# A change to a kernel

A Trainium2 kernel in raw Bass. Each change is traced through the code before it is run; then its result is given, and at the end why.

## The inputs

From the reference program:

~~~python
kernel_name = 'mk_hybrid_d1_jaxref_r8_e87bd2'
~~~

The reference program's inputs, by name, type and shape:

~~~text
L0_attn_a_hidden_state: float32 [1, 1024, 512]
L0_attn_a_wq: float32 [512, 512]
L0_attn_a_bq: float32 [512]
L0_attn_a_wk: float32 [512, 128]
L0_attn_a_bk: float32 [128]
L0_attn_a_wv: float32 [512, 128]
L0_attn_a_bv: float32 [128]
L0_attn_a_wo: float32 [512, 512]
L0_attn_a_bo: float32 [512]
L0_attn_b_scales_q: float32 [4, 4096]
L0_attn_b_scales_k: float32 [4, 1024]
L0_attn_b_scales_v: float32 [4, 1024]
L0_attn_b_scales_o: float32 [32, 512]
L0_attn_b_qw_q: int32 [512, 4096]
L0_attn_b_qw_k: int32 [512, 1024]
L0_attn_b_qw_v: int32 [512, 1024]
L0_attn_b_qw_o: int32 [4096, 512]
L0_ffn_W_base: float32 [512, 512]
L0_ffn_b_base: float32 [512]
L0_ffn_W_router: float32 [8, 512]
L0_ffn_A: float32 [8, 16, 512]
L0_ffn_B: float32 [8, 512, 16]
~~~

## The kernel

This version passes the check below. Parts that the changes do not touch are left out, as marked.

~~~python
from contextlib import ExitStack
import numpy as np
import concourse.bass as bass
from concourse import mybir
P = 128
S = 1024
D = 512
T = S // P
KC = D // P
HALF = S // 2
NH = 32
G = 8
R = NH // G
HD = D // NH
K_PART = (0, 0, 1, 0, 1, 2)
Q_PART = (0, 1, 0, 2, 1, 0)
STACK = HD * len(K_PART)
NEG = 3
KT = S // P
MM = R * (HALF // P) * 2
PTS = 4
VW = 32
BW = R * P + 2 * P
BH = R + 1
SC_B = float(P) ** -0.5
ZERO = 8.0
NE = 8
RANK = 16
# ... lines 29 to 36 stand in the diff
ALU = mybir.AluOpType
ACT = mybir.ActivationFunctionType
AX = mybir.AxisListType
ds = bass.ds
def build(nc, x_d, wq_d, bq_d, wk_d, bk_d, wv_d, bv_d, wo_d, bo_d,
# ... lines 42 to 46 left out
    with ExitStack() as ctx:
        def sb(name, shape, dt=F32):
            return ctx.enter_context(nc.sbuf_tensor(name, shape, dt))
        def sem(name):
            return ctx.enter_context(nc.semaphore(name))
        x = sb("x", [P, T, D])
# ... lines 53 to 74 stand in the diff
            xT = scoped(mem, "xT", [P, KC, S])
            proj = scoped(mem, "proj", [P, 4 * S])
            wq = proj[:, 0:KC * D].rearrange("p (k n) -> p k n", k=KC)
            wkv = proj[:, KC * D:KC * (D + 2 * P)].rearrange("p (k n) -> p k n", k=KC)
            q32 = proj[:, 3 * S:4 * S]
# ... lines 80 to 82 left out
            parts = pieces[:, S:4 * S].bitcast(BF16).rearrange("p (b c n) -> p b c n", b=2, c=3)
# ... lines 84 to 92 left out
            rc = scoped(mem, "rc", [P, 4, R])
            bqk = scoped(mem, "bqk", [P, 8])
            bv = scoped(mem, "bv", [P, P])
            bo = scoped(mem, "bo", [P, D])
# ... lines 97 to 126 stand in the diff
        s_wo = sem("s_wo")
        s_cst = sem("s_cst")
# ... lines 129 to 147 left out
        s_we = sem("s_we")
# ... lines 149 to 163 left out
        s_xb = sem("s_xb")
# ... lines 165 to 170 left out
        s_fy = sem("s_fy")
        s_fx = sem("s_fx")
        s_dve = sem("s_dve")
        s_nat = [sem(f"s_nat{b}") for b in range(T // 2)]
        s_out = sem("s_out")
        s_tab = sem("s_tab")
        s_wl = [sem(f"s_wl{c}") for c in range(KC + R)]
        s_wh = sem("s_wh")
        s_wlp = sem("s_wlp")
        s_wld = sem("s_wld")
        s_xl = sem("s_xl")
        s_dq = sem("s_dq")
        s_pj = sem("s_pj")
        s_rope = sem("s_rope")
        s_rpa = sem("s_rpa")
        s_vb = sem("s_vb")
# ... lines 187 to 200 stand in the diff
        s_ql = sem("s_qk_lo")
        s_op = sem("s_op")
# ... lines 203 to 219 stand in the diff
            for t in range(T):
                sp.dma_start(xnat[:, t, :], x_nat[t]).then_inc(s_x[t], 16)
                if t == 0:
                    sp.dma_start(ident[:], ident_d).then_inc(s_cst, 16)
            sp.dma_start(wkv[:, :, 0:P], wk_d.rearrange("(k p) n -> p k n", p=P)).then_inc(s_wqkv, 16)
            sp.dma_start(bqk[:, 0:4], bq_d.rearrange("(j p) -> p j", p=P), allow_slow_non_contiguous=True).then_inc(s_wqkv, 16)
            sp.dma_start(bqk[:, 4:5], bk_d.rearrange("(j p) -> p j", p=P), allow_slow_non_contiguous=True).then_inc(s_wqkv, 16)
# ... lines 227 to 232 stand in the diff
                sp.wait_ge(s_p3, n + 1)
                sp.dma_start(scratch[n].rearrange("c p n -> p c n"), parts[:, n % 2]).then_inc(s_scr[n], 16)
                sp.wait_ge(s_scr[n], 16)
                for b in range(len(K_PART)):
                    rows = slice(HD * b, HD * b + HD)
                    dst, part = (ks[rows], K_PART[b]) if j == 4 else (qs[rows, 8 * j:8 * j + 8, :], Q_PART[b])
# ... lines 239 to 247 left out
            sp.dma_start(wo, wo_d.rearrange("(k p) n -> p k n", p=P)).then_inc(s_wo, 16)
            sp.wait_ge(s_wt, KC + 3)
# ... lines 250 to 263 stand in the diff
                                     s_d[c:c + 1, ds(g * w, w)].rearrange("o n -> (o n)").partition_broadcast(P)).then_inc(s_wl[c], 16)
                else:
                    h = c - KC
                    sp.dma_start(sto[:, h, :].bitcast(I32), qo_d[ds(g * (R * P) + h * P, P), :]).then_inc(s_wl[c], 16)
                    sp.dma_start(scale[:, c % 2, 0:D],
                                 so_d[ds(g * R + h, 1), :].rearrange("o n -> (o n)").partition_broadcast(P)).then_inc(s_wl[c], 16)
            load_chunk(0, 0)
            load_chunk(0, 1)
            for t in range(T):
# ... lines 273 to 275 left out
                if t % 2:
                    sp.wait_ge(s_fx, t + 1)
                    for n in (t - 1, t):
                        for f in range(2):
# ... lines 280 to 292 stand in the diff
            sp.wait_ge(s_out, 16 * T)
        @block.gpsimd
        def _(pool):
            pool.iota(iota8i[:], pattern=[[1, NE]], base=0, channel_multiplier=0).then_inc(s_set, 1)
# ... lines 297 to 306 left out
            for t in range(T):
                pool.tensor_tensor(x[:, t, :], x[:, t, :], bo[:], ALU.add).then_inc(s_xb, 1)
            pool.wait_ge(s_vx, 2)
            pool.tensor_copy(vcur[:], vx[:, :, 0, :]).then_inc(s_vc, 1)
# ... lines 311 to 339 stand in the diff
                dst = xT if dst is None else dst
                act.wait_ge(s_st, phase + 1)
# ... lines 342 to 392 left out
            def high_parts(g, c):
                act.wait_ge(s_dq, g * 8 + c + 1)
                if c < KC:
                    nc.scalar.activation(wh[:, c, :], stq[:, c, :], ACT.Copy).then_inc(s_wh, 1)
                else:
                    nc.scalar.activation(woh[:, c - KC, :], sto[:, c - KC, :], ACT.Copy).then_inc(s_wh, 1)
            def mixture(q):
                for t in range(T):
                    i = T * q + t
                    act.wait_ge(s_fd, i + 1)
                    nc.scalar.activation(rts[:, t % 2, 1:2], rts[:, t % 2, 0:1], ACT.Exp).then_inc(s_fe, 1)
                    act.wait_ge(s_ft, i + 1)
                    nc.scalar.activation(hidT[:, t % 2, :], ps[:, 6, 0:P], ACT.Copy).then_inc(s_fc, 1)
                    if q == 0 and t < KC:
                        high_parts(0, t)
            mixture(0)
            norm(2, xTh)
            def values(v, par, t):
                act.wait_ge(s_pj, v + 1)
                nc.scalar.activation(vh[:, v_slot(t, par), :], ps[:, 7, P:2 * P], ACT.Copy).then_inc(s_vb, 1)
            def turned(v, t):
# ... lines 414 to 477 stand in the diff
        def _(dve):
            links = [0]
            def link(ins):
                ins.then_inc(s_dve, 1)
                links[0] += 1
                dve.wait_ge(s_dve, links[0])
            def norm(phase, src, ready, low=None):
                for t in range(T):
                    ready(t)
                    ins = nc.vector.bn_stats(stats[:, t, :], src[:, t, :])
# ... lines 488 to 523 left out
            for c in range(2):
                dve.wait_ge(s_v, c + 1)
                nc.vector.tensor_tensor(
                    vx[:, 4 * c:4 * c + 4, :, 0:HD],
                    ps[:, 6 + c, :].rearrange("p (t g d) -> p t g d", t=4, g=G),
                    bv[:].rearrange("p (t g d) -> p t g d", t=1, g=G).broadcast_to([P, 4, G, HD]),
# ... lines 530 to 546 stand in the diff
                    i = u * MM + k
                    dve.wait_ge(s_mm, i + 1)
                    nc.vector.tensor_reduce(mx[:, f, k // 2, k % 2:k % 2 + 1], ps[:, k % 2, :], AX.X, ALU.max).then_inc(s_mx, 1)
            def negate(u, f, first=False):
# ... lines 551 to 620 left out
            def dequantise(g, c):
                if c < KC:
                    dve.wait_ge(s_wl[c], g * 96 + 96)
                    w, sc = stq[:, c, :], scale[:, c % 2, :]
                else:
                    dve.wait_ge(s_wl[c], g * 32 + 32)
                    w, sc = sto[:, c - KC, :], scale[:, c % 2, 0:D]
                nc.vector.scalar_tensor_tensor(w, w.bitcast(I32), -ZERO, sc, ALU.add, ALU.mult).then_inc(s_dq, 1)
            def mixture(q, buf):
                def add(t):
                    i = T * q + t
                    dve.wait_ge(s_fy, i + 1)
                    dve.wait_ge(s_xb, T * (q + 1) + t + 1)
                    nc.vector.tensor_tensor(buf[:, t, :], buf[:, t, :], ps[:, 4 + t % 2, :], ALU.add).then_inc(s_fx, 1)
# ... lines 635 to 641 left out
            mixture(0, x)
            def low_tokens(t):
                dve.wait_ge(s_xt, 2 * T + t + 1)
                c = slice(t * P, (t + 1) * P)
# ... lines 646 to 677 stand in the diff
                                               qTh[:].rearrange("p h n -> p (h n)").bitcast(F32), ALU.mult,
                                               ALU.subtract).then_inc(s_ql, 1)
                c = slice(t * P, (t + 1) * P)
                nc.vector.tensor_tensor(kTl[:, c], ps[:, 7, 0:P], kTh[:, c].bitcast(F32), ALU.subtract).then_inc(s_ql, 1)
            def output_low(g, c):
                dve.wait_ge(s_wh, g * 8 + KC + c + 1)
                nc.vector.tensor_tensor(wol[:, c, :], sto[:, c, :], woh[:, c, :].bitcast(F32),
                                        ALU.subtract).then_inc(s_wld, 1)
# ... lines 686 to 753 stand in the diff
        @block.tensor
        def _(pe):
            mm = nc.tensor.matmul
            def norm(phase):
                for t in range(T):
# ... lines 759 to 762 left out
                    for k in range(KC):
                        ins = nc.tensor.transpose(ps[:, i % 2, k * P:(k + 1) * P], xh[:, t % 2, k * P:(k + 1) * P], ident[:])
# ... lines 765 to 893 left out
            for i in range(T):
# ... lines 895 to 897 left out
                for c in range(4):
                    ins = mm(ps[:, i % 2, :], oall[:, 4 * f + c, b * P:(b + 1) * P], wo[:, c, :],
# ... lines 900 to 918 stand in the diff
                    ins.then_inc(s_fh, 1)
# ... lines 920 to 931 stand in the diff
                    mm(out, lh, rh, start=(start and i == 0), stop=False)
# ... lines 933 to 947 stand in the diff
                    dst = ps[:, 6, h * P:(h + 1) * P] if h < R else ps[:, 7, 0:P]
# ... lines 949 to 1031 stand in the diff
        'L0_attn_b_qw_o', 'L0_ffn_W_base', 'L0_ffn_b_base', 'L0_ffn_W_router', 'L0_ffn_A', 'L0_ffn_B']
def constants():
# ... lines 1034 to 1036 left out
    cos = np.concatenate([np.cos(ang), np.cos(ang)], axis=1).astype(f)
    sin = np.concatenate([-np.sin(ang), np.sin(ang)], axis=1).astype(f)
    mask = np.where(np.tril(np.ones((P, P), bool)), 0.0, -3e38).astype(f)
    return {"ident": np.eye(P, dtype=f), "cos": cos, "sin": sin, "mask": mask}
def kernel(**inputs):
# ... lines 1042 to 1045 left out
    for name, a in [(n, inputs[n]) for n in _INS] + list(constants().items()):
        a = np.ascontiguousarray(a)
        arrays[f"in_{name}_dram"] = a
        args.append(nc.dram_tensor(f"in_{name}_dram", a.shape, mybir.dt.from_np(a.dtype), kind="ExternalInput").ap())
    args.append(nc.dram_tensor("out_0_dram", (1, S, D), F32, kind="ExternalOutput").ap())
# ... lines 1051 to 1053 left out
~~~

## The check

Each version is built for the chip and then run in the instruction-level simulator with its race detector on. The run must end, and the outputs must be finite and agree with the reference within bounds. A version can fail by a data race, a semaphore race, a deadlock, NaN or inf, wrong values, a read of memory that it has not written, or a refusal by the build. The simulator fills memory that was never written with NaN and refuses most reads of bytes that still belong to an earlier tile.

## Change 1, to the kernel above

~~~diff
--- before.py
+++ after.py
@@ -29,8 +29,13 @@
 ER = NE * RANK
 SCALING = 2.0
 EPS = 1e-5
+PSCALE = 2.0 ** 15
+FW = KC * D + KC * NE + KC * ER + 2 * D
+PSLOT = (0, 1, 2, 0)
+HALF_D = P // 2
 F32 = mybir.dt.float32
 F32R = mybir.dt.float32r
+F16 = mybir.dt.float16
 BF16 = mybir.dt.bfloat16
 I32 = mybir.dt.int32
 U32 = mybir.dt.uint32
@@ -53,22 +58,29 @@
         xnat = sb("xnat", [P, T, D])
         ident = sb("ident", [P, P])
         identb = sb("identb", [P, P], BF16)
-        wbT = sb("wbT", [P, KC, D])
-        wrT = sb("wrT", [P, KC, NE])
-        aT = sb("aT", [P, KC, ER])
-        bT = sb("bT", [P, D])
-        bb = sb("bb", [P, D])
-        xh = sb("xh", [P, 2, D])
+        fw = sb("fw", [P, FW])
+        tmp = sb("tmp", [P, 2 * D + 2 * ER])
+        xh = tmp[:, 0:2 * D].rearrange("p (b n) -> p b n", b=2)
+        hid = tmp[:, 2 * D:2 * D + 2 * ER].rearrange("p (b n) -> p b n", b=2)
         stats = sb("stats", [P, T, 6])
         mv = sb("mv", [P, T, 2])
         nrm = sb("nrm", [P, 6, T])
-        hid = sb("hid", [P, 2, ER])
         hidT = sb("hidT", [P, 2, P])
         iota8 = sb("iota8", [P, NE])
         iota8i = sb("iota8i", [P, NE], I32)
         rt8 = sb("rt8", [P, 2, 2, NE])
         rti = sb("rti", [P, 2, NE], U32)
         rts = sb("rts", [P, 2, 8])
+        svT = sb("svT", [P, KC, G])
+        sgv = sb("sgv", [P, 3, G])
+        def ffn_weights(block):
+            parts, at = [], 0
+            for n in (KC * D, KC * NE, KC * ER, D, D):
+                parts.append(block[:, at:at + n])
+                at += n
+            wbT_, wrT_, aT_ = (w.rearrange("p (k n) -> p k n", k=KC) for w in parts[0:3])
+            return wbT_, wrT_, aT_, parts[3], parts[4]
+        wbT, wrT, aT, bT, bb = ffn_weights(fw[:])
         def scoped(mem, name, shape, dt=F32):
             return mem.enter_context(nc.sbuf_tensor(name, shape, dt))
         with ExitStack() as mem:
@@ -97,30 +109,37 @@
         wo = xT[:, 0:2, :].rearrange("p a (b n) -> p (a b) n", b=2)
         raw = x[:, 0:KC, :]
         with ExitStack() as mem:
-            pTh, pTl = (scoped(mem, f"pT{c}", [P, PTS, R * P], F32R) for c in "hl")
             xTh, xTl = (scoped(mem, f"xT{c}", [P, KC, S], F32R) for c in "hl")
             wh, wl = (scoped(mem, f"w{c}", [P, KC, BW], F32R) for c in "hl")
             woh, wol = (scoped(mem, f"wo{c}", [P, R, D], F32R) for c in "hl")
-            stq = scoped(mem, "stq", [P, KC, BW])
-            sto = scoped(mem, "sto", [P, R, D])
+            st = scoped(mem, "st", [P, KC * BW + R * D])
             scale = scoped(mem, "scale", [P, 2, BW])
             qTh, qTl = (scoped(mem, f"qT{c}", [P, R, P], F32R) for c in "hl")
             kTh, kTl = (scoped(mem, f"kT{c}", [P, S], F32R) for c in "hl")
-            vh, vl = (scoped(mem, f"v{c}", [P, T + 1, P], F32R) for c in "hl")
+            vh, vl = (scoped(mem, f"v{c}", [P, T + 2, P], F16) for c in "hl")
             cTh, cTl = (scoped(mem, f"cT{c}", [P, R, P], F32R) for c in "hl")
-            rc1 = scoped(mem, "rc1", [P, BH * P])
-            rc2 = scoped(mem, "rc2", [P, BH * P])
-            cos = scoped(mem, "cosines", [P, T, P])
-            sin = scoped(mem, "sines", [P, T, P])
+            cos = scoped(mem, "cosines", [P, T, HALF_D])
             mask = scoped(mem, "mask", [P, P], BF16)
             nmb = scoped(mem, "nmb", [P, R])
             den = scoped(mem, "den", [P, R])
             rden = scoped(mem, "rden", [P, R])
+            hl = scoped(mem, "hl", [P, R, 2 * S], F16)
+            hlT1 = scoped(mem, "hlT1", [P, R, 2 * T, P], F16)
+        stq = st[:, 0:KC * BW].rearrange("p (k n) -> p k n", k=KC)
+        sto = st[:, KC * BW:].rearrange("p (h n) -> p h n", h=R)
+        hlT0 = fw[:, 0:R * (T - 1) * P].bitcast(F16).rearrange("p (h b n) -> p h b n", h=R, b=2 * (T - 1))
+        hlT = (hlT0, hlT1)
+        late = ffn_weights(st[:, 0:FW])
+        rc1, rc2 = tmp[:, 0:BH * P], tmp[:, BH * P:2 * BH * P]
+        mask32 = hl[:, 0, 0:2 * P].bitcast(F32)
         pr = x[:].rearrange("p (h b) n -> p h (b n)", h=R)
+        sin = pr[:, R - 1, :].rearrange("p (t n) -> p t n", t=T)
         def v_slot(t, par):
-            return t if t else T * par
+            return t if t > 1 else t + T * par
         ps = ctx.enter_context(nc.psum_tensor("ps", [P, 8, 512], F32))
         scratch = nc.dram_tensor("scratch", (5, 3, P, S), BF16, kind="Internal").ap()
+        fw_d = nc.dram_tensor("fw_d", (P, FW), F32, kind="Internal").ap()
+        sv_n = nc.dram_tensor("sv_n", (KC, G * P), F32, kind="Internal").ap()
         s_x = [sem(f"s_x{t}") for t in range(T)]
         s_wqkv = sem("s_wqkv")
         s_xr = sem("s_xr")
@@ -187,14 +206,18 @@
         s_qkT = sem("s_qkT")
         s_qke = sem("s_qke")
         s_sc = sem("s_sc")
-        s_pd = sem("s_pd")
         s_nb = sem("s_nb")
         s_eb = sem("s_eb")
+        s_dn = sem("s_dn")
         s_rd = sem("s_rd")
-        s_pn = sem("s_pn")
-        s_pt = sem("s_pt")
-        s_ph = sem("s_ph")
-        s_pl = sem("s_pl")
+        s_hi = sem("s_p_hi")
+        s_lo = sem("s_p_lo")
+        s_tp = [sem(f"s_turned{h}") for h in range(R)]
+        s_sv = sem("s_sv")
+        s_svn = sem("s_svn")
+        s_svs = sem("s_svs")
+        s_fws = sem("s_fws")
+        s_fw2 = sem("s_fw2")
         s_pvb = sem("s_pvb")
         s_ch_b = sem("s_ctx_hi")
         s_cx = sem("s_ctx_lo")
@@ -203,17 +226,22 @@
         s_xo = sem("s_xo")
         def flat(bank, n):
             return ps[:, bank:bank + 2, :].rearrange("p b n -> p (b n)")[:, 0:n]
-        CHUNKS = {0: (), 1: (), 2: (), 3: (0,), 4: (1, 2), 5: (3, 4), 6: (5, 6), 7: (7,)}
-        PT_PER_G = sum(t + 1 for t in range(T))
-        PT_BANK = (5, 1, 3, 4)
-        HALVED = (1, 2)
-        SHORT = 4
-        LATE_VALUES = 3
-        TURN = 4
-        def key_tile(g, t, kt):
-            return g * PT_PER_G + t * (t + 1) // 2 + kt
-        def after(g, par, t):
-            return (g, par, t + 1) if t < T - 1 else (g + 1, 1 - par, 0)
+        CHUNKS = {4: (0, 1), 5: (2, 3), 6: (4, 5), 7: (6, 7)}
+        LOADS = {2: (0, 1), 4: (2, 3), 5: (4, 5), 6: (6, 7)}
+        def before(g, t, k):
+            return (g, t - k) if t >= k else (g - 1, t - k + T)
+        def after(g, t):
+            return (g, t + 1) if t < T - 1 else (g + 1, 0)
+        def exists(g, t):
+            return not (isinstance(g, int) and g < 0)
+        def steps(step, eng):
+            for g, t in [(0, t) for t in range(T)] + [(1, 0), (1, 1)]:
+                step(g, t, g % 2)
+            with eng.Fori(0, G // 2 - 1) as gg:
+                for g, t in [(0, t) for t in range(2, T)] + [(1, t) for t in range(T)] + [(2, 0), (2, 1)]:
+                    step(gg * 2 + (g + 1), t, (g + 1) % 2)
+            for t in range(2, T):
+                step(G - 1, t, (G - 1) % 2)
         block = ctx.enter_context(nc.Block())
         @block.sync
         def _(sp):
@@ -227,6 +255,7 @@
             sp.dma_start(wq, wq_d.rearrange("(k p) n -> p k n", p=P)).then_inc(s_wqkv, 16)
             sp.dma_start(wkv[:, :, P:], wv_d.rearrange("(k p) n -> p k n", p=P)).then_inc(s_wqkv, 16)
             sp.dma_start(bv[:], bv_d.partition_broadcast(P)).then_inc(s_wqkv, 16)
+            sp.dma_start(svT[:], sv_d.rearrange("c (g p) -> p c g", p=P), allow_slow_non_contiguous=True).then_inc(s_sv, 16)
             sp.dma_start(raw, wb_d.rearrange("(t p) d -> p t d", p=P)).then_inc(s_raw, 16)
             for n, j in enumerate((4, 0, 1, 2, 3)):
                 sp.wait_ge(s_p2, n + 1)
@@ -250,14 +279,19 @@
             for b in range(T // 2):
                 sp.dma_start(x[:, 2 * b:2 * b + 2, :], x_il[:, b]).then_inc(s_xr, 16)
             sp.dma_start(bo[:], bo_d.partition_broadcast(P)).then_inc(s_xr, 16)
-            sp.dma_start(bb[:], bb_d.partition_broadcast(P)).then_inc(s_xr, 16)
+            sp.dma_start(bb, bb_d.partition_broadcast(P)).then_inc(s_xr, 16)
+            sp.wait_ge(s_svn, 3)
+            sp.dma_start(sv_n.rearrange("c (g p) -> p c g", p=P), svT[:], allow_slow_non_contiguous=True).then_inc(s_svs, 16)
+            sp.wait_ge(s_xr, 16 * 6)
+            sp.wait_ge(s_we, KC + 3)
+            sp.dma_start(fw_d, fw[:]).then_inc(s_fws, 16)
+            sp.wait_ge(s_svs, 16)
             sp.wait_ge(s_xa, T)
-            sp.dma_start(cos[:], cos_d.rearrange("(t p) d -> p t d", p=P)).then_inc(s_tab, 16)
-            sp.dma_start(sin[:], sin_d.rearrange("(t p) d -> p t d", p=P)).then_inc(s_tab, 16)
-            sp.dma_start(rc2[:, 0:P], mask_d).then_inc(s_tab, 16)
+            sp.dma_start(cos[:], cos_d[:, 0:HALF_D].rearrange("(t p) d -> p t d", p=P)).then_inc(s_tab, 16)
+            sp.dma_start(mask32, mask_d).then_inc(s_tab, 16)
             def load_chunk(g, c):
                 if c < KC:
-                    for c0, w, w_d, s_d in ((0, R * P, qq_d, sq_d), (R * P, P, qk_d, sk_d), (R * P + P, P, qv_d, sv_d)):
+                    for c0, w, w_d, s_d in ((0, R * P, qq_d, sq_d), (R * P, P, qk_d, sk_d), (R * P + P, P, qv_d, sv_n)):
                         sp.dma_start(stq[:, c, c0:c0 + w].bitcast(I32),
                                      w_d[c * P:(c + 1) * P, ds(g * w, w)]).then_inc(s_wl[c], 16)
                         sp.dma_start(scale[:, c % 2, c0:c0 + w],
@@ -280,13 +314,35 @@
                             sp.dma_start(xnat[f:P:2, n, :],
                                          x[HALF // 8 * (n % 2):HALF // 8 * (n % 2) + HALF // 8, 2 * (t // 2) + f, :]
                                          ).then_inc(s_nat[t // 2], 16)
-            with sp.Fori(0, G - 1) as g:
-                for c in range(KC + R):
-                    if c < 2:
-                        sp.wait_ge(s_wld, g * R + 1)
-                    else:
-                        sp.wait_ge(s_dq, g * 8 + 8 + c - 1)
-                    load_chunk(g + 1, c)
+            sp.wait_ge(s_nat[T // 2 - 1], 64)
+            sp.dma_start(sin, sin_d.rearrange("(t p) d -> p t d", p=P)).then_inc(s_tab, 16)
+            def hold(what, count):
+                count = sp.to_reg(count)
+                sp.wait_ge(s_tab, 48)
+                sp.wait_ge(what, count)
+            def step(g, t, par):
+                u = g * T + t
+                for h in range(R):
+                    hold(s_lo, u * R + h + 1)
+                    if h == 0 and exists(*before(g, t, 2)):
+                        hold(s_pvb, u - 1)
+                    sp.dma_start_transpose(hlT[t % 2][:, h, 0:2 * (t + 1), :],
+                                           hl[:, h, 0:2 * (t + 1) * P]).then_inc(s_tp[h], 16)
+                    if h == 1 and not (isinstance(g, int) and g == G - 1):
+                        for c in LOADS.get(t, ()):
+                            if c < 2:
+                                hold(s_wlp, g * KC + KC)
+                                hold(s_dq, g * 8 + 8)
+                            else:
+                                hold(s_dq, g * 8 + 8 + c - 1)
+                            if c == KC:
+                                hold(s_wld, g * R + R)
+                            load_chunk(g + 1, c)
+            steps(step, sp)
+            sp.wait_ge(s_wld, G * R)
+            sp.wait_ge(s_wlp, G * KC)
+            sp.wait_ge(s_fws, 16)
+            sp.dma_start(st[:, 0:FW], fw_d).then_inc(s_fw2, 16)
             for t in range(T):
                 sp.wait_ge(s_fx, T + t + 1)
                 sp.dma_start(out_nat[t], xnat[:, t, :]).then_inc(s_out, 16)
@@ -311,29 +367,28 @@
             with pool.Fori(1, G) as g:
                 pool.wait_ge(s_pv, g * (2 * KT))
                 pool.tensor_copy(vcur[:], vx[:, :, ds(g, 1), :].rearrange("p t g w -> p t (g w)")).then_inc(s_vc, 1)
-            def add_base_bias(buf, phase):
+            def add_base_bias(buf, phase, bias):
                 for t in range(T):
                     pool.wait_ge(s_xh, T * phase + t + 1)
-                    pool.tensor_tensor(buf[:, t, :], buf[:, t, :], bb[:], ALU.add).then_inc(s_xb, 1)
-            add_base_bias(x, 1)
+                    pool.tensor_tensor(buf[:, t, :], buf[:, t, :], bias, ALU.add).then_inc(s_xb, 1)
+            add_base_bias(x, 1, bb)
             def rope_add(v):
                 pool.wait_ge(s_rope, v * 4 + 4)
-                pool.tensor_tensor(rc1[:], rc1[:], rc2[:], ALU.add).then_inc(s_rpa, 1)
+                pool.tensor_tensor(rc1, rc1, rc2, ALU.add).then_inc(s_rpa, 1)
             def low_parts(g):
                 for c in range(KC):
                     pool.wait_ge(s_wh, g * 8 + c + 1)
                     pool.tensor_tensor(wl[:, c, :], stq[:, c, :], wh[:, c, :].bitcast(F32), ALU.subtract).then_inc(s_wlp, 1)
-            def group(g, last):
-                for t in range(T - 1 if last else T):
+            def step(g, t, par):
+                if not (isinstance(g, int) and g == G - 1 and t == T - 1):
                     rope_add(g * T + t + 1)
-                    if t == T - 2 and not last:
-                        low_parts(g + 1)
+                if t == T - 2 and not (isinstance(g, int) and g == G - 1):
+                    low_parts(g + 1)
             low_parts(0)
             rope_add(0)
-            with pool.Fori(0, G - 1) as g:
-                group(g, False)
-            group(G - 1, True)
-            add_base_bias(xnat, 3)
+            steps(step, pool)
+            pool.wait_ge(s_fw2, 16)
+            add_base_bias(xnat, 3, late[4])
         @block.scalar
         def _(act):
             def norm(phase, dst=None):
@@ -414,64 +469,64 @@
                 act.wait_ge(s_qkT, v + 1)
                 nc.scalar.activation(qTh[:].rearrange("p h n -> p (h n)"), ps[:, 6, :], ACT.Copy, scale=SC_B).then_inc(s_qke, 1)
                 nc.scalar.activation(kTh[:, t * P:(t + 1) * P], ps[:, 7, 0:P], ACT.Copy).then_inc(s_qke, 1)
-            def front(g, par, t, last):
+            def context_high(g, t):
+                u = g * T + t
+                act.wait_ge(s_svn, 3)
+                act.wait_ge(s_pvb, u + 1)
+                nc.scalar.activation(cTh[:].rearrange("p h n -> p (h n)"), ps[:, 5, :], ACT.Copy,
+                                     scale=sgv[:, 2, ds(g, 1)]).then_inc(s_ch_b, 1)
+            def step(g, t, par):
                 u = g * T + t
                 n = (t + 1) * P
+                last = isinstance(g, int) and g == G - 1
+                end = last and t == T - 1
+                g2, t2 = after(g, t)
                 def exponentials(h):
                     act.wait_ge(s_nb, u * R + h + 1)
-                    nc.scalar.activation(pr[:, h, 0:n], flat(2 * (h % 2), n), ACT.Exp, bias=nmb[:, h:h + 1],
+                    nc.scalar.activation(pr[:, PSLOT[h], 0:n], flat(2 * (h % 2), n), ACT.Exp, bias=nmb[:, h:h + 1],
                                          accum_out=den[:, h:h + 1]).then_inc(s_eb, 1)
-                def weigh(h):
-                    act.wait_ge(s_rd, u * R + h + 1)
-                    nc.scalar.activation(pr[:, h, 0:n], pr[:, h, 0:n], ACT.Copy, scale=rden[:, h:h + 1]).then_inc(s_pn, 1)
+                def high(h):
+                    if h % 2 == 0:
+                        act.wait_ge(s_rd, u * 2 + h // 2 + 1)
+                    if exists(*before(g, t, 1)):
+                        act.wait_ge(s_tp[h], u * 16)
+                    nc.scalar.activation(hl[:, h, 0:n], pr[:, PSLOT[h], 0:n], ACT.Copy,
+                                         scale=rden[:, h:h + 1]).then_inc(s_hi, 1)
+                if t == 2:
+                    if exists(*before(g, t, 3)):
+                        act.wait_ge(s_op, g * T)
+                    high_parts(g, 4)
+                    high_parts(g, 5)
+                if not end:
+                    values(u + 1, par if t < T - 1 else 1 - par, t2)
+                more = t == T - 2 and not last
+                if more:
+                    high_parts(g + 1, 0)
                 exponentials(0)
+                if more:
+                    high_parts(g + 1, 1)
                 exponentials(1)
-                weigh(0)
-                if t == 1:
+                high(0)
+                if t == 2:
                     high_parts(g, 6)
                     high_parts(g, 7)
-                end = last and t == T - 1
-                _, p2, t2 = after(g, par, t)
-                if t < LATE_VALUES and not end:
-                    values(u + 1, p2, t2)
                 exponentials(2)
+                high(1)
+                if more:
+                    high_parts(g + 1, 2)
                 exponentials(3)
-                if t >= LATE_VALUES and not end:
-                    values(u + 1, p2, t2)
-                weigh(2)
-                if t == T - 2 and not last:
-                    high_parts(g + 1, 0)
-            def back(g, par, t, last):
-                u = g * T + t
-                for kt in range(t + 1):
-                    act.wait_ge(s_pt, key_tile(g, t, kt) + 1)
-                    if kt >= PTS:
-                        act.wait_ge(s_pvb, key_tile(g, t, kt - PTS) + 1)
-                    nc.scalar.activation(pTh[:, kt % PTS, :], ps[:, PT_BANK[kt % PTS], :], ACT.Copy).then_inc(s_ph, 1)
-                    if kt == min(t, TURN) and not (last and t == T - 1):
-                        turned(u + 1, (t + 1) % T)
-                    if t == T - 2 and not last and kt in (2, 4):
-                        high_parts(g + 1, kt // 2)
-                if t == T - 2 and not last:
+                high(2)
+                high(3)
+                if more:
                     high_parts(g + 1, 3)
-                act.wait_ge(s_pvb, key_tile(g, t, t) + 1)
-                nc.scalar.activation(cTh[:].rearrange("p h n -> p (h n)"), ps[:, 2, :], ACT.Copy).then_inc(s_ch_b, 1)
-                if t == 0:
-                    high_parts(g, 4)
-                    high_parts(g, 5)
+                if not end:
+                    turned(u + 1, t2)
+                if exists(*before(g, t, 1)):
+                    context_high(*before(g, t, 1))
             values(0, 0, 0)
             turned(0, 0)
-            front(0, 0, 0, False)
-            with act.Fori(0, G // 2 - 1) as gg:
-                for par in range(2):
-                    for t in range(T):
-                        back(gg * 2 + par, par, t, False)
-                        front(*after(gg * 2 + par, par, t), False)
-            for n in range(2 * T):
-                g, par, t = G - 2 + n // T, n // T, n % T
-                back(g, par, t, g == G - 1)
-                if n < 2 * T - 1:
-                    front(*after(g, par, t), g == G - 1 or t == T - 1)
+            steps(step, act)
+            context_high(G - 1, T - 1)
             norm(3)
             mixture(1)
         @block.vector
@@ -530,17 +585,25 @@
                     ALU.add).then_inc(s_vx, 1)
             for n in range(2, 5):
                 q_parts(n)
+            dve.wait_ge(s_sv, 16)
+            nc.vector.tensor_reduce(sgv[:, 0, :], svT[:].rearrange("p c g -> p g c"), AX.X, ALU.max,
+                                    apply_absolute_value=True).then_inc(s_svn, 1)
+            dve.wait_ge(s_svn, 1)
+            link(nc.vector.tensor_scalar(sgv[:, 0, :], sgv[:, 0, :], 1e-30, None, ALU.max))
+            nc.vector.tensor_scalar(sgv[:, 2, :], sgv[:, 0, :], 1.0 / PSCALE, None, ALU.mult).then_inc(s_svn, 1)
+            link(nc.vector.reciprocal(sgv[:, 1, :], sgv[:, 0, :]))
+            nc.vector.tensor_tensor(svT[:], svT[:], sgv[:, 1:2, :].broadcast_to([P, KC, G]), ALU.mult).then_inc(s_svn, 1)
             for n in range(KC + 3):
                 dve.wait_ge(s_wt, n + 1)
                 src = ps[:, n % 2, :]
                 if n < KC:
                     dst = wbT[:, n, :]
                 elif n == KC:
-                    dst, src = aT[:], src.rearrange("p (k n) -> p k n", k=KC)
+                    dst, src = aT, src.rearrange("p (k n) -> p k n", k=KC)
                 elif n == KC + 1:
-                    dst = bT[:]
+                    dst = bT
                 else:
-                    dst, src = wrT[:], src[:, 0:KC * NE].rearrange("p (k n) -> p k n", k=KC)
+                    dst, src = wrT, src[:, 0:KC * NE].rearrange("p (k n) -> p k n", k=KC)
                 nc.vector.tensor_copy(dst, src).then_inc(s_we, 1)
             def maxima(u, f, k0, k1):
                 for k in range(k0, k1):
@@ -646,32 +709,38 @@
                 nc.vector.tensor_tensor(xTl[:, :, c], ps[:, t % 2, :].rearrange("p (k n) -> p k n", k=KC),
                                         xTh[:, :, c].bitcast(F32), ALU.subtract).then_inc(s_xl, 1)
             norm(2, xnat, lambda t: dve.wait_ge(s_nat[t // 2], 64), low_tokens)
-            def rope_cos(v, par, t, first=False):
+            def rope_cos(v, par, t):
                 dve.wait_ge(s_vb, v + 1)
                 slot = v_slot(t, par)
-                nc.vector.tensor_tensor(vl[:, slot, :], ps[:, 7, P:2 * P], vh[:, slot, :].bitcast(F32),
+                nc.vector.tensor_tensor(vl[:, slot, :], ps[:, 7, P:2 * P], vh[:, slot, :],
                                         ALU.subtract).then_inc(s_rope, 1)
-                if not first:
+                if not (isinstance(v, int) and v == 0):
                     dve.wait_ge(s_qkT, v)
-                nc.vector.tensor_tensor(rc1[:].rearrange("p (h d) -> p h d", h=BH), rotary_in(),
-                                        cos[:, t:t + 1, :].broadcast_to([P, BH, P]), ALU.mult).then_inc(s_rope, 1)
+                nc.vector.tensor_tensor(rc1.rearrange("p (h a d) -> p h a d", h=BH, a=2),
+                                        rotary_in().rearrange("p h (a d) -> p h a d", a=2),
+                                        cos[:, t:t + 1, :].unsqueeze(2).broadcast_to([P, BH, 2, HALF_D]),
+                                        ALU.mult).then_inc(s_rope, 1)
             def rotary_in():
                 return ps[:, 6:8, :].rearrange("p b n -> p (b n)")[:, 0:BH * P].rearrange("p (h d) -> p h d", h=BH)
             def rope_sin(t):
                 s = sin[:, t:t + 1, :].broadcast_to([P, BH, P])
-                o = rc2[:].rearrange("p (h d) -> p h d", h=BH)
+                o = rc2.rearrange("p (h d) -> p h d", h=BH)
                 for a, b in ((0, P // 2), (P // 2, 0)):
                     nc.vector.tensor_tensor(o[:, :, a:a + P // 2], rotary_in()[:, :, b:b + P // 2], s[:, :, a:a + P // 2],
                                             ALU.mult).then_inc(s_rope, 1)
             def maximum(u, h, n):
                 dve.wait_ge(s_sc, u * R + h + 1)
                 nc.vector.tensor_reduce(nmb[:, h:h + 1], flat(2 * (h % 2), n), AX.X, ALU.max, negate=True).then_inc(s_nb, 1)
-            def invert(u, h):
-                dve.wait_ge(s_eb, u * R + h + 1)
-                nc.vector.reciprocal(rden[:, h:h + 1], den[:, h:h + 1]).then_inc(s_rd, 1)
-            def weigh(u, h, n):
-                dve.wait_ge(s_rd, u * R + h + 1)
-                nc.vector.tensor_scalar(pr[:, h, 0:n], pr[:, h, 0:n], rden[:, h:h + 1], None, ALU.mult).then_inc(s_pd, 1)
+            def invert(u, a):
+                dve.wait_ge(s_eb, u * R + 2 * a + 2)
+                nc.vector.tensor_scalar(rden[:, 2 * a:2 * a + 2], den[:, 2 * a:2 * a + 2], 1.0 / PSCALE, None,
+                                        ALU.mult).then_inc(s_dn, 1)
+                dve.wait_ge(s_dn, u * 2 + a + 1)
+                nc.vector.reciprocal(rden[:, 2 * a:2 * a + 2], rden[:, 2 * a:2 * a + 2]).then_inc(s_rd, 1)
+            def low(u, h, n):
+                dve.wait_ge(s_hi, u * R + h + 1)
+                nc.vector.scalar_tensor_tensor(hl[:, h, n:2 * n], pr[:, PSLOT[h], 0:n], rden[:, h:h + 1], hl[:, h, 0:n],
+                                               ALU.mult, ALU.subtract).then_inc(s_lo, 1)
             def turned(v, t):
                 dve.wait_ge(s_qke, v * 2 + 2)
                 nc.vector.scalar_tensor_tensor(qTl[:].rearrange("p h n -> p (h n)"), ps[:, 6, :], SC_B,
@@ -686,68 +755,59 @@
             def add(v, t):
                 dve.wait_ge(s_op, v + 1)
                 nc.vector.tensor_tensor(xnat[:, t, :], xnat[:, t, :], ps[:, 4, :], ALU.add).then_inc(s_xo, 1)
-            def front(g, par, t, last, first=False):
+            def context_low(g, t):
+                u = g * T + t
+                dve.wait_ge(s_ch_b, u + 1)
+                nc.vector.scalar_tensor_tensor(cTl[:].rearrange("p h n -> p (h n)"), ps[:, 5, :], sgv[:, 2, ds(g, 1)],
+                                               cTh[:].rearrange("p h n -> p (h n)").bitcast(F32),
+                                               ALU.mult, ALU.subtract).then_inc(s_cx, 1)
+            def step(g, t, par):
                 u = g * T + t
                 n = (t + 1) * P
+                last = isinstance(g, int) and g == G - 1
                 end = last and t == T - 1
+                g2, t2 = after(g, t)
+                gp, tp = before(g, t, 1)
+                if exists(gp, tp):
+                    low(u - 1, 2, (tp + 1) * P)
+                    low(u - 1, 3, (tp + 1) * P)
+                if exists(*before(g, t, 3)):
+                    add(u - 3, before(g, t, 3)[1])
+                if t == 2:
+                    output_low(g, 0)
+                    output_low(g, 1)
+                if not last:
+                    for c in CHUNKS.get(t, ()):
+                        dequantise(g + 1, c)
+                if not end:
+                    rope_cos(u + 1, par if t < T - 1 else 1 - par, t2)
+                    rope_sin(t2)
                 maximum(u, 0, n)
                 maximum(u, 1, n)
                 invert(u, 0)
-                if not last:
-                    for c in CHUNKS[t]:
-                        dequantise(g + 1, c)
-                if t == 1:
+                maximum(u, 2, n)
+                low(u, 0, n)
+                if t == 2:
                     output_low(g, 2)
                     output_low(g, 3)
-                _, p2, t2 = after(g, par, t)
-                maximum(u, 2, n)
+                maximum(u, 3, n)
+                low(u, 1, n)
                 invert(u, 1)
-                maximum(u, 3, n)
-                if t < LATE_VALUES and not end:
-                    rope_cos(u + 1, p2, t2)
-                weigh(u, 1, n)
-                if t < LATE_VALUES and not end:
-                    rope_sin(t2)
-                invert(u, 2)
-                invert(u, 3)
-                weigh(u, 3, n)
-                if t >= LATE_VALUES and not end:
-                    rope_cos(u + 1, p2, t2)
-                    rope_sin(t2)
-                if t not in HALVED and not first:
-                    add(u - 1, (t - 1) % T)
-            def back(g, par, t, last):
-                u = g * T + t
-                for kt in range(t + 1):
-                    dve.wait_ge(s_ph, key_tile(g, t, kt) + 1)
-                    nc.vector.tensor_tensor(pTl[:, kt % PTS, :], ps[:, PT_BANK[kt % PTS], :],
-                                            pTh[:, kt % PTS, :].bitcast(F32), ALU.subtract).then_inc(s_pl, 1)
-                    if kt == min(t, TURN) and not (last and t == T - 1):
-                        turned(u + 1, (t + 1) % T)
-                if t in HALVED:
-                    add(u - 1, t - 1)
-                dve.wait_ge(s_ch_b, u + 1)
-                nc.vector.tensor_tensor(cTl[:].rearrange("p h n -> p (h n)"), ps[:, 2, :],
-                                        cTh[:].rearrange("p h n -> p (h n)").bitcast(F32), ALU.subtract).then_inc(s_cx, 1)
-                if t == 0:
-                    output_low(g, 0)
-                    output_low(g, 1)
+                if not end:
+                    turned(u + 1, t2)
+                if exists(gp, tp):
+                    context_low(gp, tp)
             dve.wait_ge(s_tab, 48)
-            link(nc.vector.tensor_copy(mask[:], rc2[:, 0:P]))
-            rope_cos(0, 0, 0, True)
+            link(nc.vector.tensor_copy(mask[:], mask32))
+            rope_cos(0, 0, 0)
             rope_sin(0)
             turned(0, 0)
-            front(0, 0, 0, False, True)
-            with dve.Fori(0, G // 2 - 1) as gg:
-                for par in range(2):
-                    for t in range(T):
-                        back(gg * 2 + par, par, t, False)
-                        front(*after(gg * 2 + par, par, t), False)
-            for n in range(2 * T):
-                g, par, t = G - 2 + n // T, n // T, n % T
-                back(g, par, t, g == G - 1)
-                if n < 2 * T - 1:
-                    front(*after(g, par, t), g == G - 1 or t == T - 1)
+            steps(step, dve)
+            low(G * T - 1, 2, S)
+            low(G * T - 1, 3, S)
+            add(G * T - 3, T - 3)
+            context_low(G - 1, T - 1)
+            add(G * T - 2, T - 2)
             add(G * T - 1, T - 1)
             norm(3, xnat, lambda t: dve.wait_ge(s_xo, (G - 1) * T + t + 1))
             mixture(1, xnat)
@@ -900,19 +960,20 @@
                              start=(c == 0), stop=(c == 3))
                 ins.then_inc(s_wom, 1)
             norm(1)
-            def mixture(q):
+            def mixture(q, weights):
+                wb, wr, wa, wbt, _ = weights
                 def low_rank(t):
                     i = T * q + t
                     pe.wait_ge(s_hw, i + 1)
                     nc.tensor.transpose(ps[:, 6, 0:P], hid[:, t % 2, :], ident[:]).then_inc(s_ft, 1)
                     pe.wait_ge(s_fc, i + 1)
-                    mm(ps[:, 4 + t % 2, :], hidT[:, t % 2, :], bT[:], start=False, stop=True).then_inc(s_fy, 1)
+                    mm(ps[:, 4 + t % 2, :], hidT[:, t % 2, :], wbt, start=False, stop=True).then_inc(s_fy, 1)
                 for t in range(T):
                     i = T * q + t
                     pe.wait_ge(s_xt, T * (2 * q + 1) + t + 1)
                     if i >= 2:
                         pe.wait_ge(s_hw, i - 1)
-                    for w, c0, c1 in ((wrT, 0, NE), (aT, NE, NE + ER)):
+                    for w, c0, c1 in ((wr, 0, NE), (wa, NE, NE + ER)):
                         for k in range(KC):
                             ins = mm(ps[:, 2 + t % 2, c0:c1], xT[:, k, t * P:(t + 1) * P], w[:, k, :],
                                      start=(k == 0), stop=(k == KC - 1))
@@ -920,12 +981,12 @@
                     if i >= 2:
                         pe.wait_ge(s_fx, i - 1)
                     for k in range(KC):
-                        mm(ps[:, 4 + t % 2, :], xT[:, k, t * P:(t + 1) * P], wbT[:, k, :],
+                        mm(ps[:, 4 + t % 2, :], xT[:, k, t * P:(t + 1) * P], wb[:, k, :],
                            start=(k == 0), stop=False)
                     if t >= 1:
                         low_rank(t - 1)
                 low_rank(T - 1)
-            mixture(0)
+            mixture(0, (wbT, wrT, aT, bT, bb))
             norm(2)
             def products(out, left, right, start, stop):
                 for i, ((lh, ll), (rh, rl)) in enumerate(zip(left, right)):
@@ -933,15 +994,16 @@
                     mm(out, lh, rl, start=False, stop=False)
                     ins = mm(out, ll, rh, start=False, stop=(stop and i == len(left) - 1))
                 return ins
-            def project(v, g, t, half):
-                if half == 0 and t == 0:
-                    pe.wait_ge(s_wlp, g * KC + KC)
+            def project(v, t, half):
                 c = slice(t * P, (t + 1) * P)
                 c0, c1 = ((0, R * P), (R * P, BW))[half]
-                ins = products(ps[:, 6 + half, 0:c1 - c0], [(xTh[:, k, c], xTl[:, k, c]) for k in range(KC)],
-                               [(wh[:, k, c0:c1], wl[:, k, c0:c1]) for k in range(KC)], True, True)
-                if half == 1:
-                    ins.then_inc(s_pj, 1)
+                return products(ps[:, 6 + half, 0:c1 - c0], [(xTh[:, k, c], xTl[:, k, c]) for k in range(KC)],
+                                [(wh[:, k, c0:c1], wl[:, k, c0:c1]) for k in range(KC)], True, True)
+            def project_all(v, g, t):
+                if t == 0:
+                    pe.wait_ge(s_wlp, g * KC + KC)
+                project(v, t, 1)
+                project(v, t, 0).then_inc(s_pj, 1)
             def turn_b(v):
                 pe.wait_ge(s_rpa, v + 1)
                 for h in range(BH):
@@ -949,83 +1011,85 @@
                     ins = nc.tensor.transpose(dst, rc1[:, h * P:(h + 1) * P], ident[:])
                 ins.then_inc(s_qkT, 1)
             def output(v, heads):
-                if 0 in heads:
-                    pe.wait_ge(s_cx, v + 1)
                 ins = products(ps[:, 4, :], [(cTh[:, h, :], cTl[:, h, :]) for h in heads],
                                [(woh[:, h, :], wol[:, h, :]) for h in heads], 0 in heads, R - 1 in heads)
                 if R - 1 in heads:
                     ins.then_inc(s_op, 1)
-            def front(g, par, t, last, first=False):
+            def output_first(g, t):
+                u = g * T + t
+                pe.wait_ge(s_cx, u + 1)
+                if exists(*before(g, t, 1)):
+                    pe.wait_ge(s_xo, u)
+                if t == 0:
+                    pe.wait_ge(s_wld, g * R + 2)
+                output(u, (0, 1))
+            def output_second(g, t):
+                if t == 0:
+                    pe.wait_ge(s_wld, g * R + R)
+                output(g * T + t, (2, 3))
+            def keys(g, t, h):
                 u = g * T + t
                 n = (t + 1) * P
+                if h >= 2:
+                    pe.wait_ge(s_eb, u * R + h - 1)
+                elif exists(*before(g, t, 1)):
+                    pe.wait_ge(s_eb, u * R + h - 1)
+                b = 2 * (h % 2)
+                for c in range(0, n, 512):
+                    w = min(512, n - c)
+                    diag = c + w == n
+                    ins = products(ps[:, b + c // 512, 0:w], [(qTh[:, h, :], qTl[:, h, :])],
+                                   [(kTh[:, c:c + w], kTl[:, c:c + w])], True, not diag)
+                    if diag:
+                        ins = mm(ps[:, b + c // 512, w - P:w], identb[:], mask[:], start=False, stop=True)
+                ins.then_inc(s_sc, 1)
+            def values(g, t, par):
+                u = g * T + t
+                for h in range(R):
+                    pe.wait_ge(s_tp[h], u * 16 + 16)
+                if exists(*before(g, t, 1)):
+                    pe.wait_ge(s_cx, u)
+                buf = hlT[t % 2]
+                for k in range(t + 1):
+                    slot = v_slot(k, par)
+                    hi, lo = buf[:, :, k, :], buf[:, :, t + 1 + k, :]
+                    out = ps[:, 5, :].rearrange("p (h n) -> p h n", h=R)
+                    mm(out, vh[:, slot, :], hi, start=(k == 0), stop=False)
+                    mm(out, vl[:, slot, :], hi, start=False, stop=False)
+                    ins = mm(out, vh[:, slot, :], lo, start=False, stop=(k == t))
+                ins.then_inc(s_pvb, 1)
+            def step(g, t, par):
+                u = g * T + t
+                last = isinstance(g, int) and g == G - 1
                 end = last and t == T - 1
-                g2, _, t2 = after(g, par, t)
+                one, two = before(g, t, 1), before(g, t, 2)
                 pe.wait_ge(s_ql, u * 2 + 2)
-                for h in range(R):
-                    if h == (1 if t < SHORT else 2) and not end:
-                        project(u + 1, g2, t2, 0)
-                    if h == 1 and not first:
-                        pe.wait_ge(s_cx, u)
-                    if h == 2 and t < LATE_VALUES and not end:
-                        project(u + 1, g2, t2, 1)
-                    if h >= 2:
-                        pe.wait_ge(s_eb, u * R + h - 1)
-                    b = 2 * (h % 2)
-                    for c in range(0, n, 512):
-                        w = min(512, n - c)
-                        diag = c + w == n
-                        ins = products(ps[:, b + c // 512, 0:w], [(qTh[:, h, :], qTl[:, h, :])],
-                                       [(kTh[:, c:c + w], kTl[:, c:c + w])], True, not diag)
-                        if diag:
-                            ins = mm(ps[:, b + c // 512, w - P:w], identb[:], mask[:], start=False, stop=True)
-                    ins.then_inc(s_sc, 1)
-                if t >= LATE_VALUES and not end:
-                    project(u + 1, g2, t2, 1)
-                if t == 1:
-                    pe.wait_ge(s_wld, g * R + R)
-                if not first:
-                    output(u - 1, (0, 1) if t in HALVED else range(R))
-            def back(g, par, t, last):
-                u = g * T + t
-                pe.wait_ge(s_pn, u * 2 + 2)
-                pe.wait_ge(s_pd, u * 2 + 2)
-                turn_at = t + 1 if t < TURN else TURN
-                for kt in range(t + PTS):
-                    if kt <= t:
-                        if kt == PTS - 1:
-                            pe.wait_ge(s_xo, u)
-                        for h in range(R):
-                            ins = nc.tensor.transpose(ps[:, PT_BANK[kt % PTS], h * P:(h + 1) * P],
-                                                      pr[:, h, kt * P:(kt + 1) * P], ident[:])
-                        ins.then_inc(s_pt, 1)
-                    if kt == turn_at and not (last and t == T - 1):
-                        turn_b(u + 1)
-                    if kt == t + 1 and t in HALVED:
-                        output(u - 1, (2, 3))
-                    if kt >= PTS - 1:
-                        k = kt - PTS + 1
-                        slot = v_slot(k, par)
-                        pe.wait_ge(s_pl, key_tile(g, t, k) + 1)
-                        products(ps[:, 2, :], [(vh[:, slot, :], vl[:, slot, :])],
-                                 [(pTh[:, k % PTS, :], pTl[:, k % PTS, :])], k == 0, k == t).then_inc(s_pvb, 1)
+                if not end:
+                    project_all(u + 1, *after(g, t))
+                keys(g, t, 0)
+                keys(g, t, 1)
+                if exists(*two):
+                    output_first(*two)
+                keys(g, t, 2)
+                keys(g, t, 3)
+                if exists(*one):
+                    values(*one, par if t >= 1 else 1 - par)
+                if not end:
+                    turn_b(u + 1)
+                if exists(*two):
+                    output_second(*two)
             pe.wait_ge(s_xl, T)
-            project(0, 0, 0, 0)
-            project(0, 0, 0, 1)
+            project_all(0, 0, 0)
             turn_b(0)
-            front(0, 0, 0, False, True)
-            with pe.Fori(0, G // 2 - 1) as gg:
-                for par in range(2):
-                    for t in range(T):
-                        back(gg * 2 + par, par, t, False)
-                        front(*after(gg * 2 + par, par, t), False)
-            for n in range(2 * T):
-                g, par, t = G - 2 + n // T, n // T, n % T
-                back(g, par, t, g == G - 1)
-                if n < 2 * T - 1:
-                    front(*after(g, par, t), g == G - 1 or t == T - 1)
-            output(G * T - 1, range(R))
+            steps(step, pe)
+            output_first(G - 1, T - 2)
+            values(G - 1, T - 1, (G - 1) % 2)
+            output_second(G - 1, T - 2)
+            output_first(G - 1, T - 1)
+            output_second(G - 1, T - 1)
             norm(3)
-            mixture(1)
+            pe.wait_ge(s_fw2, 16)
+            mixture(1, late)
 _INS = ['L0_attn_a_hidden_state', 'L0_attn_a_wq', 'L0_attn_a_bq', 'L0_attn_a_wk', 'L0_attn_a_bk', 'L0_attn_a_wv',
         'L0_attn_a_bv', 'L0_attn_a_wo', 'L0_attn_a_bo', 'L0_attn_b_scales_q', 'L0_attn_b_scales_k',
         'L0_attn_b_scales_v', 'L0_attn_b_scales_o', 'L0_attn_b_qw_q', 'L0_attn_b_qw_k', 'L0_attn_b_qw_v',
~~~

### Trace

1. Hunks in order.
- Constants: PSCALE, FW, PSLOT, HALF_D, F16.
- Resident SBUF: `fw` holds the FFN weights; `tmp` holds `xh` and `hid`; `svT` and `sgv` are new.
- Scoped SBUF: `pTh`/`pTl` go; `st`, fp16 `vh`/`vl`, `hl` and `hlT1` come. `hlT0` lies in `fw`, `rc1`/`rc2` in `tmp`, `sin` in `x`, `mask32` in `hl`. DRAM gains `fw_d` and `sv_n`.
- Semaphores: `s_dn`, `s_hi`, `s_lo`, `s_tp`, `s_sv`, `s_svn`, `s_svs`, `s_fws`, `s_fw2`.
- Helpers: `before`, `after`, `steps`, CHUNKS, LOADS.
- SP: weight save and reload, DMA transposes, chunk loads inside steps.
- Pool: steps, and a bias argument.
- ACT: step with `high` and `context_high` (bank 5 to `cTh`).
- DVE: value-scale setup, `low`, `context_low` (`cTl`), `add` (bank 4).
- PE: keys in banks 0-3, values in bank 5, output in bank 4 split in two, projection in banks 6-7.

2. Space, in bytes per partition. Resident: `x` and `xnat` 32768, identities 768, `fw` 3616*4 = 14464, `tmp` 5120, the rest about 2000, so about 55136. Scoped: `xTh`/`xTl` 32768, `wh`/`wl` 24576, `woh`/`wol` 16384, `st` 20480, `scale` 6144, q 4096, k 8192, v 2*10*128*2 = 5120, c 4096, `cos` 2048, mask and small 304, `hl` 16384, `hlT1` 16384, so 156976. The total is about 212112 against about 208 KiB, the usable size that the Trainium skill's SBUF page gives. It fits, narrowly.

3. Alias sizes. `hlT0` takes 4*7*128 = 3584 words, at most FW = 3616; as fp16 that is 4*14*128. Even t peaks at 6 and needs 2*7 = 14 blocks. Odd t peaks at 7 and needs 16, which `hlT1` has. `rc1` plus `rc2` take 1280 words, exactly `tmp`. `sin` takes 8*128 = 1024 words, exactly `pr` slot 3, and PSLOT (0,1,2,0) never names 3.

4. Does head 3 overwrite slot 0 too early? `exponentials(3)` waits `s_nb` at u*4+4. DVE's `maximum(u, 3, n)` comes after `low(u, 0, n)`, and `high(0)` is earlier on ACT. The next step's `exponentials(0)` waits for `maximum(u+1, 0)`, which follows `low(u, 3)` on DVE. Slot 0 is safe.

5. `hl` and `hlT` reuse. `high(h)` waits `s_tp[h]` at u*16, so the previous transpose has landed. The transpose for u waits `s_pvb` at u-1, meaning values(u-2) are done, which frees the buffer of the same parity. `values` waits u'*16+16 on every head. The transpose is issued from SP, fp16, SBUF destination, 128 partitions: legal by the DMA page, and only one stream transposes.

6. Scaling. `rden` becomes 2^15/den, so p is at most 32768, below the fp16 limit of 65504. `sv_n` is sv divided by its per-column maximum; `sgv[:, 2]` restores smax/2^15 per context partition d. The algebra holds.

7. Who orders the save of `fw` before `hlT0` is written? `sp.dma_start(fw_d, fw[:]).then_inc(s_fws, 16)` reads `fw`. The first transpose into `hlT[0]` waits `s_tab`, `s_lo` and nothing on `s_fws`; the only `sp.wait_ge(s_fws, 16)` stands after all steps. The DMA page says that two DMAs are not ordered across engines and that the completion semaphore is the ordering available. This WAR is open, though a long phase separates the two in time.

8. Banks 4 and 5. values(u-1) waits `s_cx` at u-1, so `context_low(u-2)` has read bank 5. `context_high(u-1)` waits `s_pvb` at u, and `context_low` follows `s_ch_b`. For bank 4, `output_first(u')` waits `s_xo` at u'. Both banks are ordered.

9. `cTh` and `cTl` are single buffers. Who holds their rewrite until the output product has read them? PE in step u issues `output_first(*two)`, keys 2 and 3, `values(*one, ...)`, `turn_b(u + 1)`, and only then `output_second(*two)`. The last reads `cTh[:, 2:4]` and `cTl[:, 2:4]` of u-2.
ACT at the end of step u runs `context_high(u-1)`, which overwrites all of `cTh`. Its waits are `s_svn` at 3 and `s_pvb` at u; the latter is raised by values(u-1), issued before `output_second(u-2)`.
Trip u=2: PE raises `s_pvb` to 2, raises `s_qkT` to 4 through `turn_b(3)`, then starts reading `cTh` heads 2 and 3 of u=0. ACT passes `turned(3)` with `s_qkT` >= 4, passes `s_pvb` >= 2, and writes `cTh` for u=1. Could another wait cover it? The one raised by this read is `s_op`. ACT waits on it only at t == 2 with `act.wait_ge(s_op, g * T)`, for g >= 1, and that count concerns an earlier group.

10. DVE is the same: `context_low(1)` in step 2 waits `s_ch_b` at 2. Its preceding `add` concerns u-3, so `s_op` at u-2; the read at issue raises `s_op` to u-1. `cTl` is also rewritten without an order.

11. Middle trip u=20: `output_second` handles 18 after `s_pvb` 20; `context_high(19)` needs `s_pvb` 20. The tail is sharper: PE runs `values(G-1, T-1)`, then at once `output_second(G-1, T-2)`. ACT, with its heads finished, runs `context_high(63)` as soon as `s_pvb` is 64, while the six 512-column matmuls are reading. There is not even a `turned` between them. The deleted code issued `output(u - 1, (2, 3))` at kt == t+1, before the last value product that released the context copy; the new order loses that protection.

12. Remaining places. v slots: tokens 0 and 1 alternate by parity; slot 2 of the next group is written after `project_all` in step (g+1, 1), which PE issues after values(g, 7). Chunks: SP loads 0,1 at t=2, DVE dequantises them at t=4, and chunks 2,3 wait `s_dq` g*8+9 and g*8+10, which that step raises. No cycle appears. `st` is reloaded after `s_wld` 32 and `s_wlp` 32. `mask32` is copied before any `high`.

13. Weighing. Space and operand rules appear to hold and no cycle is seen, so the build and start should succeed. Two unordered pairs stand: the `fw` save against the transpose into `hlT0`, and the `cTh`/`cTl` rewrite against `output_second`. The second has no ordering chain in any step and truly overlaps in the tail. The forecast is a data race; wrong values would be only its consequence.

Verdict before the run: it fails with a data race (chance of passing: 6 in 100).

### Result

The version failed with a data race.

~~~text
RaceCondition: Single-core race (core 0)
WRITE(cTh) without proper synchronization with prior op READ(cTh) which is PE instruction #2377, but this WRITE is only synchronized with PE instructions through #2375.
Prior Instruction I-8477 :  PE Matmult out=[dt.float32@ps_set+2048:[[4096, 128], [1, 512]]] in=[dt.float32r@wol_set+1024:[[2048, 128], [1, 512]], dt.float32r@cTh_set+256:[[512, 128], [1, 128]]] start_tensor_calc=False stop_tensor_calc=False tile_size=(128, 128) tile_position=(0, 0) 
Current Instruction I-2339 : ACT Activation wait:S[s_pvb]>=2 out=[dt.float32r@cTh_set:[[512, 128], [1, 512]]] in=[dt.float32@ps_set+2560:[[4096, 128], [1, 512]], 0, dt.float32@sgv_set+16:[[24, 128], [1, 1]], 0] func=ActivationFunctionType.Copy  update:S[s_ctx_hi]++1
~~~

## Trying a fix

Step 9 names it: ACT's write of `cTh`, waiting only `s_pvb` >= 2, is ordered through PE #2375, while `output_second` reads `cTh` at #2377. `context_high` must wait `s_op`; step 10's `cTl` follows through `s_ch_b`. Step 7's save is mended with `s_fws` before the transposes.

~~~diff
--- before.py
+++ after.py
@@ -339,8 +339,8 @@
                                 hold(s_wld, g * R + R)
                             load_chunk(g + 1, c)
+            sp.wait_ge(s_fws, 16)
             steps(step, sp)
             sp.wait_ge(s_wld, G * R)
             sp.wait_ge(s_wlp, G * KC)
-            sp.wait_ge(s_fws, 16)
             sp.dma_start(st[:, 0:FW], fw_d).then_inc(s_fw2, 16)
             for t in range(T):
@@ -473,4 +473,6 @@
                 u = g * T + t
                 act.wait_ge(s_svn, 3)
+                if exists(*before(g, t, 1)):
+                    act.wait_ge(s_op, u)
                 act.wait_ge(s_pvb, u + 1)
                 nc.scalar.activation(cTh[:].rearrange("p h n -> p (h n)"), ps[:, 5, :], ACT.Copy,
~~~

For context u, `s_op` >= u means that the output of u-1 has read both context buffers. PE raises that count without needing context u, so no cycle appears, in the tail either: `output_second(G - 1, T - 2)` precedes `output_first(G - 1, T - 1)`. The moved `s_fws` wait needs only the earlier save. No space is added. The risk left is a later fault that the early stop hid, in the looped steps or the reload. Chance of passing: 80 in 100.

The patched version passed the check.

The run confirms that the `s_op` wait cures the fault, for `cTl` too, in the simulator; the patched version was not run on a chip. "Waiting only `s_pvb`" omits `s_svn` and the earlier `s_qkT` >= 4: #2375 is the last transpose of `turn_b(3)`. "Must wait `s_op`" is too strong, since `output_second` could precede `values`. The moved `s_fws` wait mends nothing: `s_tab` already orders the save. The late `output_second` stays.

## Why change 1 failed

The rule comes from the message and the code: a write to a single buffer that another engine reads must be ordered after the last read, here by a wait for a count raised at or after that read. The old kernel issued every `output` for u-1 before the last value product of u, so its `s_pvb` wait was enough.

The values could be wrong on a chip as well: the Trainium skill's overview calls unsynchronised concurrent access to the same memory a real hazard.

The trace in hindsight. The forecast was right. Step 9 decided it, with the exact trip u=2 that the message reports; steps 10 and 11 extend it correctly to `cTl` and the tail.

Step 7 is false in "This WAR is open". The transposes wait for `s_tab` at 48, which needs the full increments of the `cos`, mask and `sin` loads, issued after the save on the same queue. These loads and the save have 128 partitions, so k = 16, and the Trainium skill's DMA page says that each engine's increment lands only after every earlier write from that engine. The save's writes, which follow its reads of `fw`, are among them. Step 13 repeats the error in "Two unordered pairs stand"; the context rewrite is the one cause. The pass of the patched version, which holds both waits, does not test the save alone.

To carry over. When a read of a buffer, or a part of it, is moved behind the product whose semaphore releases the buffer's next writer, check that this writer is still ordered after the last read, by a count that this read or something ordered after it raises.
